# A change to a kernel

A Trainium2 kernel in Tile for eight cores. Each change is traced through the code before it is run; then its result is given, and at the end why.

## The inputs

From the reference program:

~~~python
kernel_name = 'mk_adj_resnorm_d2_adj_256_c4acf1'
~~~

The reference program's inputs, by name, type and shape, before any split over the cores:

~~~text
x: bfloat16 [128, 128, 256]
adj: bfloat16 [128, 128, 128]
L0_gnn_w_se: bfloat16 [3, 256]
L0_gnn_b_se: bfloat16 [3]
L0_gnn_conv1_w: bfloat16 [256, 256, 1]
L0_gnn_bn1_g: bfloat16 [256]
L0_gnn_bn1_b: bfloat16 [256]
L0_gnn_bn1_m: bfloat16 [256]
L0_gnn_bn1_v: bfloat16 [256]
L0_gnn_conv2_w: bfloat16 [256, 256, 17]
L0_gnn_bn2_g: bfloat16 [256]
L0_gnn_bn2_b: bfloat16 [256]
L0_gnn_bn2_m: bfloat16 [256]
L0_gnn_bn2_v: bfloat16 [256]
L0_gnn_w_msg: bfloat16 [256, 256]
L0_gnn_b_msg: bfloat16 [256]
L0_gnn_w_ih: bfloat16 [768, 512]
L0_gnn_b_ih: bfloat16 [768]
L0_gnn_w_hh: bfloat16 [768, 256]
L0_gnn_b_hh: bfloat16 [768]
L1_gnn_weight: bfloat16 [256, 256]
L1_gnn_bias: bfloat16 [256]
~~~

## The kernel

This version passes the check below.

~~~python
import concourse.bass as bass
import concourse.tile as tile
from concourse import mybir
BF = mybir.dt.bfloat16
F32 = mybir.dt.float32
AF = mybir.ActivationFunctionType
OP = mybir.AluOpType
EPS = 1e-5
LV = 2
Q = 1 << LV
MB = 128 // Q
PADM = 8 // Q
M = MB + 2 * PADM
NB = 16
GB = 4
NG = NB // GB
GROUPS = [(0, 4), (4, 4), (8, 4), (12, 2), (14, 2)]
TAPS = 17
def bitrev(v):
    r = 0
    for _ in range(LV):
        r = (r << 1) | (v & 1)
        v >>= 1
    return r
def input_shard_spec():
    a = ("core_a", "core_b", "hbm")
    return {"x": (a, None, None), "adj": (a, None, None)}
def fir_leaves(taps, phases, sub, depth):
    if depth == 0:
        return [(taps, phases[0])]
    a, b = taps[0::2], taps[1::2]
    s = [t | (b[i] if i < len(b) else frozenset()) for i, t in enumerate(a)]
    e, o = phases[0::2], phases[1::2]
    ze = e[1:] + [(e[0][0], e[0][1] + 1)]
    d0 = lambda: [sub(u, v) for u, v in zip(e, o)]
    d2 = lambda: [sub(u, v) for u, v in zip(ze, o)]
    return (fir_leaves(a, d0(), sub, depth - 1) + fir_leaves(s, o, sub, depth - 1)
            + fir_leaves(b, d2(), sub, depth - 1))
def kernel(tc, ins, outs):
    nc = tc.nc
    V, G, A, T = nc.vector, nc.gpsimd, nc.scalar, nc.tensor
    ins = {k: v[tuple(slice(None) for _ in v.shape)] for k, v in ins.items()}
    out = outs[0][:, :, :]
    x, adj = ins["x"], ins["adj"]
    groups = [list(range(8))]
    from contextlib import ExitStack
    with ExitStack() as es:
        cp = es.enter_context(tc.tile_pool(name="const", bufs=1))
        wk = es.enter_context(tc.tile_pool(name="work", bufs=2))
        w1 = es.enter_context(tc.tile_pool(name="work1", bufs=1))
        big = es.enter_context(tc.tile_pool(name="big", bufs=1))
        pcv = es.enter_context(tc.tile_pool(name="pcv", bufs=1, space=bass.MemoryType.PSUM))
        pm = es.enter_context(tc.tile_pool(name="pm", bufs=5, space=bass.MemoryType.PSUM))
        def bank(name):
            return pm.tile([128, 512], F32, name=name, tag="mm")
        def bankb(name):
            return pm.tile([128, 1024], BF, name=name, tag="mm")
        xs = [cp.tile([128, GB, 256], BF, name=f"xs{g}") for g in range(NG)]
        adjn = cp.tile([128, NB, 128], BF, name="adjn")
        w1n = cp.tile([128, 2, 256], BF, name="w1n")
        wmn = cp.tile([128, 2, 256], BF, name="wmn")
        w2n = big.tile([128, 2, 256 * TAPS], BF, name="w2n", offset=0)
        wihn = cp.tile([128, 6, 512], BF, name="wihn")
        whhn = cp.tile([128, 6, 256], BF, name="whhn")
        wL = cp.tile([128, 2, 256], BF, name="wL")
        wsen = cp.tile([3, 256], BF, name="wsen")
        rows = cp.tile([32, 128], BF, name="rows")
        bmsg = cp.tile([128, 256], BF, name="bmsg")
        bL = cp.tile([128, 256], BF, name="bL")
        bse = cp.tile([128, 3], BF, name="bse")
        S, C = nc.sync, nc.scalar
        ident = cp.tile([128, 128], BF, name="ident")
        V.memset(ident[:], 1.0)
        G.affine_select(out=ident[:], in_=ident[:], compare_op=OP.is_equal, fill=0.0, base=0,
                        pattern=[[-1, 128]], channel_multiplier=1)
        G.dma_start(out=wsen[:], in_=ins["L0_gnn_w_se"])
        r = 0
        rowof = {}
        for nm in ("bn1_g", "bn1_b", "bn1_m", "bn1_v", "bn2_g", "bn2_b", "bn2_m", "bn2_v", "b_ih", "b_hh"):
            t = ins["L0_gnn_" + nm]
            n = t.shape[0] // 128
            rowof[nm] = r
            (G, C)[r // 2 % 2].dma_start(out=rows[r:r + n, :], in_=t.rearrange("(t p) -> t p", p=128))
            r += n
        nrow = r
        def ldx(g):
            S.dma_start(out=xs[g][:], in_=x[GB * g:GB * g + GB].rearrange("b n d -> n b d"))
        ldx(0)
        S.dma_start(out=w1n[:], in_=ins["L0_gnn_conv1_w"].rearrange("(t p) i k -> p t (i k)", p=128))
        ldx(1)
        ldx(2)
        ldx(3)
        w2src = ins["L0_gnn_conv2_w"].rearrange("(t p) i k -> p t (i k)", p=128)
        def ldw2(h):
            for t in range(2):
                sl = slice(h * 128 * TAPS, (h + 1) * 128 * TAPS)
                S.dma_start(out=w2n[:, t, sl], in_=w2src[:, t, sl])
        ldw2(0)
        S.dma_start(out=wmn[:], in_=ins["L0_gnn_w_msg"].rearrange("(t p) i -> p t i", p=128))
        ldw2(1)
        S.dma_start(out=bmsg[:], in_=ins["L0_gnn_b_msg"].unsqueeze(0).to_broadcast([128, 256]))
        S.dma_start(out=bse[:], in_=ins["L0_gnn_b_se"].unsqueeze(0).to_broadcast([128, 3]))
        S.dma_start(out=adjn[:], in_=adj.rearrange("b n m -> n b m"))
        S.dma_start(out=whhn[:], in_=ins["L0_gnn_w_hh"].rearrange("(t p) i -> p t i", p=128))
        S.dma_start(out=wihn[:], in_=ins["L0_gnn_w_ih"].rearrange("(t p) i -> p t i", p=128))
        S.dma_start(out=wL[:], in_=ins["L1_gnn_weight"].rearrange("(t p) o -> p t o", p=128))
        S.dma_start(out=bL[:], in_=ins["L1_gnn_bias"].unsqueeze(0).to_broadcast([128, 256]))
        perm = cp.tile([128, 128], BF, name="perm")
        V.tensor_copy(perm[:].rearrange("p (q m) -> p q m", m=MB)[:, 0], ident[:, 0::Q])
        for q in range(1, Q):
            V.tensor_copy(perm[:].rearrange("p (q m) -> p q m", m=MB)[:, q], ident[:, bitrev(q)::Q])
        invp = cp.tile([128, 128], BF, name="invp")
        pi_ = bankb("pinv")
        T.transpose(pi_[:, 0:128], perm[:], ident[:])
        V.tensor_copy(invp[:], pi_[:, 0:128])
        mhalf = cp.tile([128, 8], F32, name="mhalf")
        V.memset(mhalf[:], -0.5)
        hp = cp.tile([128, 2, Q, NB, M], BF, name="hp")
        for kt in range(2):
            v = hp[:, kt].rearrange("p q b m -> p (q b) m")
            V.memset(v[:, :, 0:PADM], 0.0)
            V.memset(v[:, :, PADM + MB:M], 0.0)
        pv = bankb("pv")
        T.transpose(pv[:, 0:nrow], rows[0:nrow, :], ident[0:nrow, 0:nrow])
        vec = cp.tile([128, nrow], F32, name="vec")
        V.tensor_copy(vec[:], pv[:, 0:nrow])
        def vc(nm, n=2, off=0):
            return vec[:, rowof[nm] + off:rowof[nm] + off + n]
        sc = {}
        for k in ("1", "2"):
            s_ = cp.tile([128, 2], F32, name="scale" + k)
            b_ = cp.tile([128, 2], F32, name="bias" + k)
            V.tensor_scalar(s_[:], vc(f"bn{k}_v"), EPS, None, OP.add)
            G.tensor_tensor(s_[:], s_[:], mhalf[:, 0:2], OP.pow)
            V.tensor_tensor(s_[:], s_[:], vc(f"bn{k}_g"), OP.mult)
            V.tensor_tensor(b_[:], s_[:], vc(f"bn{k}_m"), OP.mult)
            V.tensor_tensor(b_[:], vc(f"bn{k}_b"), b_[:], OP.subtract)
            sc[k] = (s_, b_)
        brz = cp.tile([128, 4], F32, name="brz")
        V.tensor_tensor(brz[:], vc("b_ih", 4), vc("b_hh", 4), OP.add)
        V.tensor_scalar(brz[:, 0:2], brz[:, 0:2], 0.5, None, OP.mult)
        V.tensor_scalar(brz[:, 2:4], brz[:, 2:4], -0.5, None, OP.mult)
        evac_ctr = [0]
        def evac(o, i):
            evac_ctr[0] += 1
            if evac_ctr[0] % 2:
                A.copy(o, i)
            else:
                V.tensor_copy(o, i)
        def wtrans(dst, nat, n_ot, n_kt):
            for kt in range(n_kt):
                for o0 in range(0, n_ot, 8):
                    n = min(8, n_ot - o0)
                    p = bankb("wt")
                    for j in range(n):
                        T.transpose(p[:, 128 * j:128 * j + 128], nat[:, o0 + j, 128 * kt:128 * kt + 128], ident[:])
                    evac(dst[:, kt, 128 * o0:128 * (o0 + n)], p[:, 0:128 * n])
        w1T = cp.tile([128, 2, 256], BF, name="w1T")
        wmT = cp.tile([128, 2, 256], BF, name="wmT")
        wseT = cp.tile([128, 2, 4], BF, name="wseT")
        wihT = cp.tile([128, 4, 768], BF, name="wihT")
        whhT = cp.tile([128, 2, 768], BF, name="whhT")
        wtrans(w1T, w1n, 2, 2)
        wtrans(wmT, wmn, 2, 2)
        pse = bankb("pse")
        for kt in range(2):
            T.transpose(pse[:, 4 * kt:4 * kt + 3], wsen[:, 128 * kt:128 * kt + 128], ident[0:3, 0:3])
        V.tensor_copy(wseT[:, :, 0:3], pse[:, 0:8].rearrange("p (k c) -> p k c", c=4)[:, :, 0:3])
        xT = cp.tile([128, 2, NB * 128], BF, name="xT")
        xT2 = cp.tile([128, 2, NB * 128], BF, name="xT2")
        adjT = cp.tile([128, NB, 128], BF, name="adjT")
        nmpT = cp.tile([128, 2, NB * 128], BF, name="nmpT")
        tabL = cp.tile([128, NB, 32], BF, name="tabL")
        tabR = cp.tile([128, NB, 32], BF, name="tabR")
        RBs = [cp.tile([128, 512], BF, name=f"RB{i}") for i in range(2)]
        for t_ in RBs:
            G.memset(t_[:], 0.0)
        V.memset(tabL[:], 0.0)
        V.memset(tabR[:], 0.0)
        V.memset(tabL[:, :, 14:16], -1.0)
        V.memset(tabR[:, :, 12:14], 1.0)
        def stage_x(g):
            p = bankb("px")
            for kt in range(2):
                for b in range(GB):
                    T.transpose(p[:, 512 * kt + 128 * b:512 * kt + 128 * b + 128],
                                xs[g][:, b, 128 * kt:128 * kt + 128], perm[:])
            sl = slice(512 * g, 512 * g + 512)
            V.tensor_copy(xT[:, :, sl], p[:].rearrange("p (k c) -> p k c", k=2))
            G.tensor_scalar(xT2[:, :, sl], xT[:, :, sl], 2.0, None, OP.mult)
            for ot in range(2):
                p = bank("pc1")
                for kt in range(2):
                    T.matmul(p[:], lhsT=w1T[:, kt, 128 * ot:128 * ot + 128], rhs=xT[:, kt, sl],
                             start=(kt == 0), stop=(kt == 1))
                A.activation(hp[:, ot, :, GB * g:GB * g + GB, PADM:PADM + MB].rearrange("p q b m -> p b q m"),
                             p[:].rearrange("p (b q m) -> p b q m", q=Q, b=GB), AF.Relu,
                             bias=sc["1"][1][:, ot:ot + 1], scale=sc["1"][0][:, ot:ot + 1])
        def stage_s():
            ps = bank("ps")
            for b in range(NB):
                for kt in range(2):
                    T.matmul(ps[:, 4 * b:4 * b + 3], lhsT=xT[:, kt, 128 * b:128 * b + 128], rhs=wseT[:, kt, 0:3],
                             start=(kt == 0), stop=(kt == 1))
            s = w1.tile([128, NB, 3], F32, name="s")
            s2 = w1.tile([128, NB, 3], F32, name="s2")
            sq = w1.tile([128, NB, 1], F32, name="sq")
            V.tensor_tensor(s[:], ps[:, 0:4 * NB].rearrange("p (b c) -> p b c", c=4)[:, :, 0:3],
                            bse[:].unsqueeze(1).to_broadcast([128, NB, 3]), OP.add)
            tl, tr = tabL[:], tabR[:]
            V.tensor_copy(tr[:, :, 0:3], s[:])
            V.tensor_tensor(tr[:, :, 6:9], s[:], tr[:, :, 0:3], OP.subtract)
            V.tensor_copy(tr[:, :, 3:6], tr[:, :, 0:3])
            V.tensor_copy(tr[:, :, 9:12], tr[:, :, 6:9])
            for c, o in ((0, 0), (3, 6), (6, 0), (9, 6)):
                V.tensor_scalar(tl[:, :, c:c + 3], tr[:, :, o:o + 3], 2.0, None, OP.mult)
            V.tensor_tensor(s2[:], s[:], s[:], OP.mult)
            V.tensor_tensor(sq[:], s2[:, :, 0:1], s2[:, :, 1:2], OP.add)
            V.tensor_tensor(sq[:], sq[:], s2[:, :, 2:3], OP.add)
            V.tensor_copy(tr[:, :, 14:15], sq[:])
            V.tensor_tensor(tr[:, :, 15:16], sq[:], tr[:, :, 14:15], OP.subtract)
            V.tensor_scalar(tl[:, :, 12:14], tr[:, :, 14:16], -1.0, None, OP.mult)
        def stage_msg(g):
            ap_ = wk.tile([128, GB, Q, MB], BF, name="ap_")
            for q in range(Q):
                G.tensor_copy(ap_[:, :, q], adjn[:, GB * g:GB * g + GB, bitrev(q)::Q])
            p = bankb("pa")
            for b in range(GB):
                T.transpose(p[:, 128 * b:128 * b + 128], ap_[:, b].rearrange("p q m -> p (q m)"), ident[:])
            A.copy(adjT[:, GB * g:GB * g + GB].rearrange("p b n -> p (b n)"), p[:, 0:512])
            tl, tr = tabL[:, GB * g:GB * g + GB], tabR[:, GB * g:GB * g + GB]
            pt = bankb("pt")
            T.transpose(pt[:, 0:128], tl.rearrange("p b c -> p (b c)"), ident[:])
            T.transpose(pt[:, 128:256], tr.rearrange("p b c -> p (b c)"), invp[:])
            LT = wk.tile([128, 128], BF, name="LT")
            V.tensor_copy(LT[:], pt[:, 0:128])
            RB = RBs[g % 2]
            for b in range(GB):
                A.copy(RB[32 * b:32 * b + 32, 128 * b:128 * b + 128], pt[32 * b:32 * b + 32, 128:256])
            pd = bank("pd")
            T.matmul(pd[:], lhsT=LT[:], rhs=RB[:], start=True, stop=True)
            ex = wk.tile([128, 512], BF, name="ex")
            A.activation(ex[:], pd[:], AF.Exp)
            at = wk.tile([128, GB, 128], BF, name="at")
            G.tensor_tensor(at[:].rearrange("p b n -> p (b n)"), ex[:],
                            adjT[:, GB * g:GB * g + GB].rearrange("p b n -> p (b n)"), OP.mult)
            msg = wk.tile([128, GB, 256], BF, name="msg")
            for h in range(GB // 2):
                p = bank("pm_")
                for b2 in range(2):
                    for kt in range(2):
                        T.matmul(p[:, 256 * b2:256 * b2 + 256], lhsT=xT[:, kt, 128 * (GB * g + 2 * h + b2):128 * (GB * g + 2 * h + b2 + 1)],
                                 rhs=wmT[:, kt], start=(kt == 0), stop=(kt == 1))
                V.tensor_tensor(msg[:, 2 * h:2 * h + 2], p[:].rearrange("p (b d) -> p b d", b=2),
                                bmsg[:].unsqueeze(1).to_broadcast([128, 2, 256]), OP.add)
            V.tensor_scalar(msg[:], msg[:], 0.0, None, OP.max)
            for dt in range(2):
                p = bank("pn")
                for b in range(GB):
                    T.matmul(p[:, 128 * b:128 * b + 128], lhsT=msg[:, b, 128 * dt:128 * dt + 128],
                             rhs=at[:, b].rearrange("p (m h j) -> p j h m", h=2, j=2), start=True, stop=True)
                A.copy(nmpT[:, dt, 512 * g:512 * g + 512], p[:])
        slots = {}
        def add_slot(s):
            slots[s] = len(slots)
        for k in range(TAPS):
            add_slot(frozenset([k]))
        for k in range(0, 16, 2):
            add_slot(frozenset([k, k + 1]))
        for k in range(0, 16, 4):
            add_slot(frozenset([k, k + 2]))
        for k in range(0, 16, 4):
            add_slot(frozenset([k + 1, k + 3]))
        for k in range(0, 16, 4):
            add_slot(frozenset([k, k + 1, k + 2, k + 3]))
        NS = len(slots)
        w2T = cp.tile([128, 2, NS, 256], BF, name="w2T")
        def stage_w2(kt):
            for k0 in range(0, TAPS, 4):
                n = min(4, TAPS - k0)
                p = bankb("w2")
                for k in range(n):
                    for ot in range(2):
                        nat = w2n[:, ot].rearrange("p (i k) -> p i k", k=TAPS)
                        T.transpose(p[:, 256 * k + 128 * ot:256 * k + 128 * ot + 128],
                                    nat[:, 128 * kt:128 * kt + 128, k0 + k], ident[:])
                evac(w2T[:, kt, k0:k0 + n].rearrange("p k o -> p (k o)"), p[:, 0:256 * n])
            W = w2T[:, kt]
            V.tensor_tensor(W[:, 17:25], W[:, 0:16:2], W[:, 1:16:2], OP.add)
            V.tensor_tensor(W[:, 25:29], W[:, 0:16:4], W[:, 2:16:4], OP.add)
            G.tensor_tensor(W[:, 29:33], W[:, 1:16:4], W[:, 3:16:4], OP.add)
            V.tensor_tensor(W[:, 33:37], W[:, 17:25:2], W[:, 18:25:2], OP.add)
        sig = []
        def stage_pre(b0, nb):
            cache = {}
            n = [0]
            def ap(view):
                t, sh = view
                return t, sh
            def sub(u, v):
                key = (u, v)
                if key in cache:
                    return cache[key]
                (ku, su), (kv, sv) = u, v
                lu, lv = lens[ku] - su, lens[kv] - sv
                ln = min(lu, lv)
                sig.append(wk.tile([128, 2, nb, M], BF, name=f"sig{n[0]}"))
                k = ("s", len(sig) - 1)
                lens[k] = ln
                n[0] += 1
                (G if n[0] % 3 == 0 else V).tensor_tensor(
                    src(k)[:, :, :, 0:ln], src(ku)[:, :, :, su:su + ln], src(kv)[:, :, :, sv:sv + ln], OP.subtract)
                cache[key] = (k, 0)
                return cache[key]
            lens = {("h", p): M for p in range(Q)}
            def src(k):
                if k[0] == "h":
                    return hp[:, :, bitrev(k[1]), b0:b0 + nb, :]
                return sig[k[1]][:]
            lv = fir_leaves([frozenset([k]) for k in range(TAPS)], [(("h", p), 0) for p in range(Q)], sub, LV)
            return [(taps, lambda kt, i, k=k, sh=sh: src(k)[:, kt, :, sh + i:sh + i + MB])
                    for taps, (k, sh) in lv]
        xcT = {}
        def stage_conv(g, ot, leaves):
            b0, nb = GROUPS[g]
            W_, LW = 128 * nb, nb * MB
            cs = slice(128 * b0, 128 * b0 + W_)
            if ot == 0:
                xcT[g] = wk.tile([128, 2, W_], BF, name="xc")
            xc = xcT[g]
            pc = pcv.tile([128, 3, 512], F32, name="pc")
            m1 = wk.tile([128, 3, LW], F32, name="m1")
            u = wk.tile([128, 3, 2, LW], BF, name="u")
            for j1 in (0, 2, 1):
                for j2 in (0, 2, 1):
                    taps, view = leaves[3 * j1 + j2]
                    o = pc[:, j1, LW * j2:LW * j2 + LW].rearrange("p (b m) -> p b m", m=MB)
                    mm = [(i, kt) for kt in range(2) for i in range(len(taps))]
                    for c, (i, kt) in enumerate(mm):
                        T.matmul(o, lhsT=w2T[:, kt, slots[taps[i]], 128 * ot:128 * ot + 128],
                                 rhs=view(kt, i), start=(c == 0), stop=(c == len(mm) - 1))
                A.copy(m1[:, j1], pc[:, j1, LW:2 * LW])
                pj = pc[:, j1, 0:4 * LW].rearrange("p (h c) -> p h c", c=2 * LW)[:, :, 0:LW]
                V.tensor_tensor(u[:, j1], pj, m1[:, j1].unsqueeze(1).to_broadcast([128, 2, LW]), OP.add)
            v = wk.tile([128, W_], BF, name="v")
            vv = v[:].rearrange("p (b q m) -> p q b m", q=Q, m=MB)
            uv = u[:].rearrange("p a h (b m) -> p (a h) b m", m=MB)
            V.tensor_tensor(vv, uv[:, 0:4], uv[:, 2:6], OP.add)
            v2 = wk.tile([128, W_], BF, name="v2")
            V.scalar_tensor_tensor(v2[:], v[:], sc["2"][0][:, ot:ot + 1], xT[:, ot, cs], OP.mult, OP.add)
            A.activation(xc[:, ot], v2[:], AF.Relu, bias=sc["2"][1][:, ot:ot + 1])
        yT_t = {}
        def stage_gate(g):
            b0, nb = GROUPS[g]
            W_ = 128 * nb
            cs = slice(128 * b0, 128 * b0 + W_)
            def mm(p, c0, parts):
                ks = []
                if "h" in parts:
                    ks += [(whhT[:, kt], xT[:, kt, cs]) for kt in range(2)]
                if "i" in parts:
                    ks += [(wihT[:, 2 + kt], nmpT[:, kt, cs]) for kt in range(2)]
                    ks += [(wihT[:, kt], xcT[g][:, kt]) for kt in range(2)]
                for c, (w, r_) in enumerate(ks):
                    T.matmul(p, lhsT=w[:, c0:c0 + 128], rhs=r_, start=(c == 0), stop=(c == len(ks) - 1))
            yT = wk.tile([128, 2, W_], BF, name="yT")
            yT_t[g] = yT
            rr = wk.tile([128, 2, W_], BF, name="rr")
            zz = wk.tile([128, 2, W_], BF, name="zz")
            nn = wk.tile([128, 2, W_], BF, name="nn")
            tt = w1.tile([128, 2, W_], F32, name="tt")
            for ot in range(2):
                p = bank("pr")[:, 0:W_]
                mm(p, 128 * ot, "hi")
                A.activation(rr[:, ot], p, AF.Tanh, bias=brz[:, ot:ot + 1], scale=0.5)
                V.tensor_scalar(rr[:, ot], rr[:, ot], 0.5, 0.5, OP.mult, OP.add)
            for ot in range(2):
                p = bank("ph")[:, 0:W_]
                mm(p, 512 + 128 * ot, "h")
                V.scalar_tensor_tensor(tt[:, ot], p, vc("b_hh", 1, 4 + ot), rr[:, ot], OP.add, OP.mult)
            for ot in range(2):
                p = bank("pi")[:, 0:W_]
                mm(p, 512 + 128 * ot, "i")
                V.tensor_tensor(tt[:, ot], p, tt[:, ot], OP.add)
                A.activation(nn[:, ot], tt[:, ot], AF.Tanh, bias=vc("b_ih", 1, 4 + ot))
            for ot in range(2):
                p = bank("pz")[:, 0:W_]
                mm(p, 256 + 128 * ot, "hi")
                A.activation(zz[:, ot], p, AF.Tanh, bias=brz[:, 2 + ot:3 + ot], scale=-0.5)
            V.tensor_scalar(zz[:], zz[:], 0.5, 0.5, OP.mult, OP.add)
            V.tensor_tensor(nn[:], nn[:], xT[:, :, cs], OP.subtract)
            V.tensor_tensor(nn[:], nn[:], zz[:], OP.mult)
            V.tensor_tensor(yT[:], xT2[:, :, cs], nn[:], OP.add)
        wLc = cp.tile([128, 2, 256], BF, name="wLc")
        def stage_wL():
            ones = cp.tile([128, 128], BF, name="ones")
            V.memset(ones[:], 1.0 / 256)
            p = bank("pw")
            for kt in range(2):
                T.matmul(p[:, 0:256], lhsT=ones[:], rhs=wL[:, kt], start=(kt == 0), stop=(kt == 1))
            for kt in range(2):
                V.scalar_tensor_tensor(wLc[:, kt], p[:, 0:256], -1.0, wL[:, kt], OP.mult, OP.add)
        def rstd_of(mv, nb, name):
            ve = wk.tile([128, nb], F32, name=name + "v")
            rs = wk.tile([128, nb], F32, name=name)
            nm = wk.tile([128, nb], F32, name=name + "n")
            V.tensor_scalar(ve[:], mv[:, :, 1], EPS, None, OP.add)
            G.tensor_tensor(rs[:], ve[:], mhalf[:, 0:nb], OP.pow)
            V.scalar_tensor_tensor(nm[:], mv[:, :, 0], -1.0, rs[:], OP.mult, OP.mult)
            return rs, nm
        def stage_out(g):
            b0, nb = GROUPS[g]
            last = g == len(GROUPS) - 1
            yT = yT_t[g]
            py = bankb("py")
            for b in range(nb):
                for kt in range(2):
                    T.transpose(py[:, 256 * b + 128 * kt:256 * b + 128 * kt + 128],
                                yT[:, kt, 128 * b:128 * b + 128], ident[:])
            st = wk.tile([128, nb, 6], F32, name="st")
            mv = wk.tile([128, nb, 2], F32, name="mv")
            for b in range(nb):
                V.bn_stats(st[:, b], py[:, 256 * b:256 * b + 256])
                V.bn_aggr(mv[:, b], st[:, b])
            rs, nm = rstd_of(mv, nb, "rs")
            x1 = wk.tile([128, nb, 256], BF, name="x1")
            su = wk.tile([128, nb, 256], BF, name="su")
            for h in range(nb // 2):
                p = bank("pp")
                for b2 in range(2):
                    b = 2 * h + b2
                    for kt in range(2):
                        T.matmul(p[:, 256 * b2:256 * b2 + 256], lhsT=yT[:, kt, 128 * b:128 * b + 128],
                                 rhs=wLc[:, kt], start=(kt == 0), stop=(kt == 1))
                for b2 in range(2):
                    b = 2 * h + b2
                    A.activation(su[:, b], p[:, 256 * b2:256 * b2 + 256], AF.Copy, scale=rs[:, b:b + 1])
                    A.activation(x1[:, b], py[:, 256 * b:256 * b + 256], AF.Identity, bias=nm[:, b:b + 1],
                                 scale=rs[:, b:b + 1])
                (V if last else G).tensor_tensor(x1[:, 2 * h:2 * h + 2], x1[:, 2 * h:2 * h + 2],
                                                 bL[:].unsqueeze(1).to_broadcast([128, 2, 256]), OP.add)
            st2 = wk.tile([128, nb, 6], F32, name="st2")
            mv2 = wk.tile([128, nb, 2], F32, name="mv2")
            oN = wk.tile([128, nb, 256], BF, name="oN")
            for h in range(nb // 2):
                p = bank("po")
                for b2 in range(2):
                    b = 2 * h + b2
                    T.matmul(p[:, 256 * b2:256 * b2 + 256], lhsT=adjT[:, b0 + b], rhs=su[:, b],
                             start=True, stop=False)
                    T.matmul(p[:, 256 * b2:256 * b2 + 256], lhsT=invp[:], rhs=x1[:, b],
                             start=False, stop=True)
                for b2 in range(2):
                    b = 2 * h + b2
                    V.bn_stats(st2[:, b], p[:, 256 * b2:256 * b2 + 256])
                    V.bn_aggr(mv2[:, b], st2[:, b])
                rs2, nm2 = rstd_of(mv2[:, 2 * h:2 * h + 2], 2, "rt")
                for b2 in range(2):
                    b = 2 * h + b2
                    A.activation(oN[:, b], p[:, 256 * b2:256 * b2 + 256], AF.Identity, bias=nm2[:, b2:b2 + 1],
                                 scale=rs2[:, b2:b2 + 1])
            ev = big.tile([128, 8, nb * 256], BF, name=f"ev{nb}", offset=0)
            with tc.collective(replica_groups=groups, shared_outs=[ev[:]], sems=1) as cc:
                (recv,) = cc.sems
                cc.remote_dma_broadcast_einops(ev[:], oN[:].rearrange("p b d -> p (b d)"), remote_sem=recv,
                                               repeat="R p f -> S p R f")
                cc.wait_inc(recv, 16, acquire=[ev[:]])
            dst = out.rearrange("(r b) n d -> r n b d", r=8)
            for r in range(8):
                S.dma_start(out=dst[r, :, b0:b0 + nb], in_=ev[:, r].rearrange("p (b d) -> p b d", b=nb))
        for g in range(NG):
            stage_x(g)
        stage_w2(0)
        stage_w2(1)
        n = len(GROUPS)
        lv = {0: stage_pre(*GROUPS[0])}
        stage_s()
        stage_conv(0, 0, lv[0])
        stage_msg(0)
        stage_conv(0, 1, lv[0])
        stage_msg(1)
        wtrans(whhT, whhn, 6, 2)
        wtrans(wihT, wihn, 6, 4)
        stage_wL()
        for g in range(n):
            if g + 1 < n:
                lv[g + 1] = stage_pre(*GROUPS[g + 1])
                stage_conv(g + 1, 0, lv[g + 1])
            stage_gate(g)
            if g + 1 < n:
                stage_conv(g + 1, 1, lv[g + 1])
            if g < 2:
                stage_msg(g + 2)
            stage_out(g)
~~~

## The check

Each version is built for the chip and then run in the instruction-level simulator with its race detector on. The run must end, and the outputs must be finite and agree with the reference within bounds. A version can fail by a data race, a semaphore race, a deadlock, NaN or inf, wrong values, a read of memory that it has not written, or a refusal by the build. The simulator fills memory that was never written with NaN and refuses most reads of bytes that still belong to an earlier tile. Tile gives a tile its slot at its first write; tiles of one tag take their slots in the order in which the code first writes them, while other ready work may be reordered; a deadlock over slots is found when the kernel is built.

## Change 1, to the kernel above

~~~diff
--- before.py
+++ after.py
@@ -49,7 +49,7 @@
         wk = es.enter_context(tc.tile_pool(name="work", bufs=2))
         w1 = es.enter_context(tc.tile_pool(name="work1", bufs=1))
         big = es.enter_context(tc.tile_pool(name="big", bufs=1))
-        pcv = es.enter_context(tc.tile_pool(name="pcv", bufs=1, space=bass.MemoryType.PSUM))
+        pcv = es.enter_context(tc.tile_pool(name="pcv", bufs=3, space=bass.MemoryType.PSUM))
         pm = es.enter_context(tc.tile_pool(name="pm", bufs=5, space=bass.MemoryType.PSUM))
         def bank(name):
             return pm.tile([128, 512], F32, name=name, tag="mm")
@@ -80,7 +80,7 @@
             t = ins["L0_gnn_" + nm]
             n = t.shape[0] // 128
             rowof[nm] = r
-            (G, C)[r // 2 % 2].dma_start(out=rows[r:r + n, :], in_=t.rearrange("(t p) -> t p", p=128))
+            C.dma_start(out=rows[r:r + n, :], in_=t.rearrange("(t p) -> t p", p=128))
             r += n
         nrow = r
         def ldx(g):
@@ -120,26 +120,25 @@
             v = hp[:, kt].rearrange("p q b m -> p (q b) m")
             V.memset(v[:, :, 0:PADM], 0.0)
             V.memset(v[:, :, PADM + MB:M], 0.0)
-        pv = bankb("pv")
-        T.transpose(pv[:, 0:nrow], rows[0:nrow, :], ident[0:nrow, 0:nrow])
         vec = cp.tile([128, nrow], F32, name="vec")
-        V.tensor_copy(vec[:], pv[:, 0:nrow])
+        sc = {k: (cp.tile([128, 2], F32, name="scale" + k), cp.tile([128, 2], F32, name="bias" + k)) for k in "12"}
+        brz = cp.tile([128, 4], F32, name="brz")
         def vc(nm, n=2, off=0):
             return vec[:, rowof[nm] + off:rowof[nm] + off + n]
-        sc = {}
-        for k in ("1", "2"):
-            s_ = cp.tile([128, 2], F32, name="scale" + k)
-            b_ = cp.tile([128, 2], F32, name="bias" + k)
-            V.tensor_scalar(s_[:], vc(f"bn{k}_v"), EPS, None, OP.add)
-            G.tensor_tensor(s_[:], s_[:], mhalf[:, 0:2], OP.pow)
-            V.tensor_tensor(s_[:], s_[:], vc(f"bn{k}_g"), OP.mult)
-            V.tensor_tensor(b_[:], s_[:], vc(f"bn{k}_m"), OP.mult)
-            V.tensor_tensor(b_[:], vc(f"bn{k}_b"), b_[:], OP.subtract)
-            sc[k] = (s_, b_)
-        brz = cp.tile([128, 4], F32, name="brz")
-        V.tensor_tensor(brz[:], vc("b_ih", 4), vc("b_hh", 4), OP.add)
-        V.tensor_scalar(brz[:, 0:2], brz[:, 0:2], 0.5, None, OP.mult)
-        V.tensor_scalar(brz[:, 2:4], brz[:, 2:4], -0.5, None, OP.mult)
+        def stage_vec():
+            pv = bankb("pv")
+            T.transpose(pv[:, 0:nrow], rows[0:nrow, :], ident[0:nrow, 0:nrow])
+            V.tensor_copy(vec[:], pv[:, 0:nrow])
+            for k in ("1", "2"):
+                s_, b_ = sc[k]
+                V.tensor_scalar(s_[:], vc(f"bn{k}_v"), EPS, None, OP.add)
+                G.tensor_tensor(s_[:], s_[:], mhalf[:, 0:2], OP.pow)
+                V.tensor_tensor(s_[:], s_[:], vc(f"bn{k}_g"), OP.mult)
+                V.tensor_tensor(b_[:], s_[:], vc(f"bn{k}_m"), OP.mult)
+                V.tensor_tensor(b_[:], vc(f"bn{k}_b"), b_[:], OP.subtract)
+            V.tensor_tensor(brz[:], vc("b_ih", 4), vc("b_hh", 4), OP.add)
+            V.tensor_scalar(brz[:, 0:2], brz[:, 0:2], 0.5, None, OP.mult)
+            V.tensor_scalar(brz[:, 2:4], brz[:, 2:4], -0.5, None, OP.mult)
         evac_ctr = [0]
         def evac(o, i):
             evac_ctr[0] += 1
@@ -160,12 +159,11 @@
         wseT = cp.tile([128, 2, 4], BF, name="wseT")
         wihT = cp.tile([128, 4, 768], BF, name="wihT")
         whhT = cp.tile([128, 2, 768], BF, name="whhT")
-        wtrans(w1T, w1n, 2, 2)
-        wtrans(wmT, wmn, 2, 2)
-        pse = bankb("pse")
-        for kt in range(2):
-            T.transpose(pse[:, 4 * kt:4 * kt + 3], wsen[:, 128 * kt:128 * kt + 128], ident[0:3, 0:3])
-        V.tensor_copy(wseT[:, :, 0:3], pse[:, 0:8].rearrange("p (k c) -> p k c", c=4)[:, :, 0:3])
+        def stage_wse():
+            pse = bankb("pse")
+            for kt in range(2):
+                T.transpose(pse[:, 4 * kt:4 * kt + 3], wsen[:, 128 * kt:128 * kt + 128], ident[0:3, 0:3])
+            V.tensor_copy(wseT[:, :, 0:3], pse[:, 0:8].rearrange("p (k c) -> p k c", c=4)[:, :, 0:3])
         xT = cp.tile([128, 2, NB * 128], BF, name="xT")
         xT2 = cp.tile([128, 2, NB * 128], BF, name="xT2")
         adjT = cp.tile([128, NB, 128], BF, name="adjT")
@@ -187,7 +185,9 @@
                                 xs[g][:, b, 128 * kt:128 * kt + 128], perm[:])
             sl = slice(512 * g, 512 * g + 512)
             V.tensor_copy(xT[:, :, sl], p[:].rearrange("p (k c) -> p k c", k=2))
-            G.tensor_scalar(xT2[:, :, sl], xT[:, :, sl], 2.0, None, OP.mult)
+            G.tensor_scalar(xT2[:, :, sl], xT[:, :, sl], 2.0, 0.0, OP.mult, OP.add)
+        def stage_c1(g):
+            sl = slice(512 * g, 512 * g + 512)
             for ot in range(2):
                 p = bank("pc1")
                 for kt in range(2):
@@ -196,6 +196,7 @@
                 A.activation(hp[:, ot, :, GB * g:GB * g + GB, PADM:PADM + MB].rearrange("p q b m -> p b q m"),
                              p[:].rearrange("p (b q m) -> p b q m", q=Q, b=GB), AF.Relu,
                              bias=sc["1"][1][:, ot:ot + 1], scale=sc["1"][0][:, ot:ot + 1])
+        msgs = {}
         def stage_s():
             ps = bank("ps")
             for b in range(NB):
@@ -254,6 +255,9 @@
                 V.tensor_tensor(msg[:, 2 * h:2 * h + 2], p[:].rearrange("p (b d) -> p b d", b=2),
                                 bmsg[:].unsqueeze(1).to_broadcast([128, 2, 256]), OP.add)
             V.tensor_scalar(msg[:], msg[:], 0.0, None, OP.max)
+            msgs[g] = (msg, at)
+        def stage_nmp(g):
+            msg, at = msgs[g]
             for dt in range(2):
                 p = bank("pn")
                 for b in range(GB):
@@ -328,19 +332,19 @@
             if ot == 0:
                 xcT[g] = wk.tile([128, 2, W_], BF, name="xc")
             xc = xcT[g]
-            pc = pcv.tile([128, 3, 512], F32, name="pc")
             m1 = wk.tile([128, 3, LW], F32, name="m1")
             u = wk.tile([128, 3, 2, LW], BF, name="u")
             for j1 in (0, 2, 1):
+                pc = pcv.tile([128, 512], F32, name="pc")
                 for j2 in (0, 2, 1):
                     taps, view = leaves[3 * j1 + j2]
-                    o = pc[:, j1, LW * j2:LW * j2 + LW].rearrange("p (b m) -> p b m", m=MB)
+                    o = pc[:, LW * j2:LW * j2 + LW].rearrange("p (b m) -> p b m", m=MB)
                     mm = [(i, kt) for kt in range(2) for i in range(len(taps))]
                     for c, (i, kt) in enumerate(mm):
                         T.matmul(o, lhsT=w2T[:, kt, slots[taps[i]], 128 * ot:128 * ot + 128],
                                  rhs=view(kt, i), start=(c == 0), stop=(c == len(mm) - 1))
-                A.copy(m1[:, j1], pc[:, j1, LW:2 * LW])
-                pj = pc[:, j1, 0:4 * LW].rearrange("p (h c) -> p h c", c=2 * LW)[:, :, 0:LW]
+                A.copy(m1[:, j1], pc[:, LW:2 * LW])
+                pj = pc[:, 0:4 * LW].rearrange("p (h c) -> p h c", c=2 * LW)[:, :, 0:LW]
                 V.tensor_tensor(u[:, j1], pj, m1[:, j1].unsqueeze(1).to_broadcast([128, 2, LW]), OP.add)
             v = wk.tile([128, W_], BF, name="v")
             vv = v[:].rearrange("p (b q m) -> p q b m", q=Q, m=MB)
@@ -350,6 +354,7 @@
             V.scalar_tensor_tensor(v2[:], v[:], sc["2"][0][:, ot:ot + 1], xT[:, ot, cs], OP.mult, OP.add)
             A.activation(xc[:, ot], v2[:], AF.Relu, bias=sc["2"][1][:, ot:ot + 1])
         yT_t = {}
+        gst = {}
         def stage_gate(g):
             b0, nb = GROUPS[g]
             W_ = 128 * nb
@@ -368,7 +373,7 @@
             rr = wk.tile([128, 2, W_], BF, name="rr")
             zz = wk.tile([128, 2, W_], BF, name="zz")
             nn = wk.tile([128, 2, W_], BF, name="nn")
-            tt = w1.tile([128, 2, W_], F32, name="tt")
+            tt = wk.tile([128, 2, W_], F32, name="tt")
             for ot in range(2):
                 p = bank("pr")[:, 0:W_]
                 mm(p, 128 * ot, "hi")
@@ -378,6 +383,9 @@
                 p = bank("ph")[:, 0:W_]
                 mm(p, 512 + 128 * ot, "h")
                 V.scalar_tensor_tensor(tt[:, ot], p, vc("b_hh", 1, 4 + ot), rr[:, ot], OP.add, OP.mult)
+            gst[g] = (mm, yT, rr, zz, nn, tt, cs, W_)
+        def stage_gate2(g):
+            mm, yT, rr, zz, nn, tt, cs, W_ = gst[g]
             for ot in range(2):
                 p = bank("pi")[:, 0:W_]
                 mm(p, 512 + 128 * ot, "i")
@@ -408,6 +416,7 @@
             G.tensor_tensor(rs[:], ve[:], mhalf[:, 0:nb], OP.pow)
             V.scalar_tensor_tensor(nm[:], mv[:, :, 0], -1.0, rs[:], OP.mult, OP.mult)
             return rs, nm
+        ost = {}
         def stage_out(g):
             b0, nb = GROUPS[g]
             last = g == len(GROUPS) - 1
@@ -439,6 +448,10 @@
                                  scale=rs[:, b:b + 1])
                 (V if last else G).tensor_tensor(x1[:, 2 * h:2 * h + 2], x1[:, 2 * h:2 * h + 2],
                                                  bL[:].unsqueeze(1).to_broadcast([128, 2, 256]), OP.add)
+            ost[g] = (x1, su)
+        def stage_outb(g):
+            b0, nb = GROUPS[g]
+            x1, su = ost[g]
             st2 = wk.tile([128, nb, 6], F32, name="st2")
             mv2 = wk.tile([128, nb, 2], F32, name="mv2")
             oN = wk.tile([128, nb, 256], BF, name="oN")
@@ -468,27 +481,49 @@
             dst = out.rearrange("(r b) n d -> r n b d", r=8)
             for r in range(8):
                 S.dma_start(out=dst[r, :, b0:b0 + nb], in_=ev[:, r].rearrange("p (b d) -> p b d", b=nb))
-        for g in range(NG):
-            stage_x(g)
-        stage_w2(0)
-        stage_w2(1)
         n = len(GROUPS)
-        lv = {0: stage_pre(*GROUPS[0])}
-        stage_s()
-        stage_conv(0, 0, lv[0])
-        stage_msg(0)
-        stage_conv(0, 1, lv[0])
-        stage_msg(1)
-        wtrans(whhT, whhn, 6, 2)
-        wtrans(wihT, wihn, 6, 4)
-        stage_wL()
-        for g in range(n):
-            if g + 1 < n:
-                lv[g + 1] = stage_pre(*GROUPS[g + 1])
-                stage_conv(g + 1, 0, lv[g + 1])
-            stage_gate(g)
-            if g + 1 < n:
-                stage_conv(g + 1, 1, lv[g + 1])
-            if g < 2:
-                stage_msg(g + 2)
-            stage_out(g)
+        lv = {}
+        with tc.manual_schedule(engines={mybir.EngineType.PE}):
+            stage_x(0)
+            wtrans(w1T, w1n, 2, 2)
+            stage_x(1)
+            stage_vec()
+            stage_c1(0)
+            stage_x(2)
+            stage_c1(1)
+            stage_x(3)
+            stage_c1(2)
+            stage_c1(3)
+            stage_wse()
+            stage_s()
+            stage_w2(0)
+            wtrans(wmT, wmn, 2, 2)
+            stage_w2(1)
+            lv[0] = stage_pre(*GROUPS[0])
+            stage_conv(0, 0, lv[0])
+            stage_msg(0)
+            wtrans(whhT, whhn, 6, 2)
+            stage_conv(0, 1, lv[0])
+            stage_nmp(0)
+            wtrans(wihT, wihn, 6, 4)
+            stage_wL()
+            nm = 1
+            for g in range(n):
+                if g + 1 < n:
+                    lv[g + 1] = stage_pre(*GROUPS[g + 1])
+                    stage_conv(g + 1, 0, lv[g + 1])
+                if g:
+                    stage_out(g - 1)
+                if nm < NG:
+                    stage_msg(nm)
+                stage_gate(g)
+                if g + 1 < n:
+                    stage_conv(g + 1, 1, lv[g + 1])
+                if g:
+                    stage_outb(g - 1)
+                if nm < NG:
+                    stage_nmp(nm)
+                    nm += 1
+                stage_gate2(g)
+            stage_out(n - 1)
+            stage_outb(n - 1)
~~~

### Trace

1. Hunks in order.
- `pcv` goes from bufs=1 to bufs=3.
- The `rows` loads all go on the scalar queue.
- The `vec`, `sc` and `brz` tiles are made early and filled in `stage_vec`.
- `pse` moves to `stage_wse`. The `w1T` and `wmT` transposes move to the bottom.
- `xT2` gets `2.0, 0.0, mult, add`. conv1 splits off as `stage_c1`.
- `stage_msg` splits into msg and nmp, passing `msg, at`.
- `pc` becomes `[128, 512]`, one per `j1`.
- The gate splits through `gst`, and `tt` moves from `w1` to `wk`.
- The output stage splits through `ost` (`x1, su`).
- The driver is reordered under `manual_schedule` for PE.

2. PSUM space. Before, `pc` was 3*512*4 = 6144 bytes, 3 banks with 1 buffer, plus 5 banks for tag `mm`: 8. Now `pc` is 2048 bytes, 1 bank with 3 buffers, plus 5: 8. It fits the 8 banks exactly.

3. SBUF space. `tt` is 2*512*4 = 4096 bytes. Moving it from one buffer to two adds 4096, so the total needs adding up, with sizes rounded to 32 bytes.
- const loads: xs 8192, adjn 4096, w1n 1024, wmn 1024, wihn 6144, whhn 3072, wL 1024, wsen 512, rows 256, bmsg 512, bL 512, bse 32. That is 26400.
- ident, perm and invp 768, mhalf 32, hp 2*4*16*36*2 = 9216, vec 128, scales and biases 128, brz 32: 36704.
- w1T and wmT 2048, wseT 32, wihT 6144, whhT 3072: 48000.
- xT and xT2 16384, adjT 4096, nmpT 8192, tabs 2048, RBs 2048: 80768.
- w2T has 17+8+4+4+4 = 37 slots: 2*37*256*2 = 37888, giving 118656. wLc and ones add 1280: 119936.
- big: w2n is 17408 and ev4 is 16384, both at offset 0: 17408. Running total 137344.
- work, one buffer: ap_, LT, ex, at and msg 5376. Ten sig tiles (4 at the first level, 2 for each of 3 children) of 576: 5760. xc, m1, u, v and v2: 2048+1536+1536+1024+1024 = 7168. yT, rr, zz and nn 8192. tt 4096. The small statistics tiles 448. x1, su and oN 6144. Sum 37184, doubled 74368.
- work1: 192+192+64 = 448.

The total is 212160. The Trainium skill's SBUF page gives about 208 KiB usable, about 212,800. It leaves about 650 bytes: tight, but inside, unless the builder holds more constants than the code shows.

4. The new `pc` indices. With nb=4, LW=128: `pc[:, 0:4 * LW]` is 0:512, the whole tile. The split with c=256 and `[:, :, 0:LW]` reads 0:128 and 256:384, which are j2=0 and j2=2. `m1` reads 128:256, j2=1. All three are written before the reads. With nb=2, LW=64: blocks 0:64 and 128:192, and the middle 64:128. Nothing unwritten is read.

5. Can the `start` flags of three groups in one bank lose a partial sum? `start=(c == 0)` clears written-bits over the whole bank, but each j2 group ends with its `stop` before the next begins, and a clear leaves data alone. PE runs in program order. The sums stay.

6. Does a later `pc` collide with an evacuation? j1=0, 2 and 1 now take three separate banks. The fourth `pc` must wait until the copy to `m1` and the add into `u` have released the first. Those depend on `m1` and `u` slots (two each), freed by V's `vv` add of an earlier conv. No later PE work is in that chain.

7. Who writes before the first read in the new order?
- `stage_x(0)` needs xs0 and perm, both issued above it.
- `wtrans(w1T...)` precedes `stage_c1(0)`, and so does `stage_vec`, which fills `vec`, `sc` and `brz`.
- hp pads are memset earlier, and all four c1 calls precede `stage_pre`.
- `stage_wse` precedes `stage_s`, which needs xT of all four groups; stage_x(3) is before it. Column 3 of `wseT` is not read: `rhs=wseT[:, kt, 0:3]`.
- `wtrans(wmT...)` precedes `stage_msg(0)`.
- whhT, wihT and wLc are done before the loop.
- `ps` column 3 of each four is unwritten and excluded by `[:, :, 0:3]`.

8. nmpT against the gates. nmp(0) comes before the loop. g=0: msg(1), gate(0) reads nmpT batches 0-3, then nmp(1). g=1: msg(2), gate(1) reads 4-7, then nmp(2). g=2: msg(3), gate(2) reads 8-11, then nmp(3). g=3 and g=4 read 12-15, written. In g=3 `nm` is 4, so both guards are false. adjT for outb(g-1) is written by the msg of the same batches earlier.

9. Name capture. The driver sets `nm = 1` in the kernel scope, where `for nm in` lived. `vc` takes `nm` as its parameter and `rstd_of` assigns its own local, so neither sees the integer. `mm` saved in `gst` closes over its own `g`, so `xcT[g]` is right in gate2. `sc` has keys "1" and "2" from the string.

10. Slots of two-buffer tags across the split stages.
- xc: conv(g+1,0) writes the second buffer while xc[g] lives until gate2(g), the end of iteration g. conv(g+2,0) comes after that.
- yT: made in gate(g), first written in gate2(g). It is read by out(g) in iteration g+1, and by out(4) after the loop. yT(g+2) is first written at the end of iteration g+2, after out(g).
- tt and rr: gate(g+2) follows gate2(g).
- msg and at: msg(k+2) follows nmp(k).
- x1 and su: out(g+2) follows outb(g).
- sig: pre(g+2) reuses those of group g, last read by conv(g,1), one iteration earlier.

No tile is asked for before its predecessor's last reader in code order.

11. Can the fixed PE order deadlock over the five `mm` banks? Every `mm` tile is first written by PE, so slot order equals PE order. In out with nb=4, `py` is held until the x1 activations, while 2 `pp` tiles come and go: three live at most. The x1 activation needs `rs`, which comes from `bn_stats` on py. In msg, pa, pt, pd and two pm_ are each drained by ops on earlier data. `RB` rewriting waits on pd of g-2, already earlier on PE. No backward edge appears.

12. ev over w2n. stage_w2(0) and stage_w2(1) precede the first outb, and the collective with `shared_outs=[ev[:]]` and `wait_inc(recv, 16)` is unchanged. All cores run one order, g=0 to 4. The later outb calls follow the earlier output DMAs by tile dependency, as the collective declares ev. Whether the collective puts anything on PE inside `manual_schedule` is not in the printed lines.

13. Operands. G `tensor_scalar` with two immediates reads and writes SBUF, so no PSUM on GpSimd. x*2+0 keeps the values. The `rows` loads on the scalar queue are plain bf16, with no cast. The transposes into bf16 banks are unchanged.

14. Weighing. No fault was found. The riskiest new accesses are the work tiles kept across stages, above all yT. They close on `stage_gate2(g)` standing last in the iteration, with `stage_out(g - 1)` in the next. What remains is the margin of about 650 bytes and the unseen behaviour of the manual schedule. The forecast is that it passes.

Verdict before the run: it passes the check (chance of passing: 82 in 100).

### Result

The version passed the check.

## Why change 1 passed

A near version read memory that it had not written, or went out of bounds:

~~~text
concourse.bass_interp.WorkerFailure: Worker process crashed during simulation: 1 (exit code 1), 2 (exit code 1), 3 (exit code 1), 4 (exit code 1), 5 (exit code 1), 6 (exit code 1), 7 (exit code 1), 8 (exit code 1)
Worker 1 raised RuntimeError: Attempt to read data for sbuf tensor bias1_177 (id: 29) accessed memory that's uninitialized
(The other workers' errors are in this exception's `raised`, and on stderr.)
~~~

From that version to this one:

~~~diff
--- before.py
+++ after.py
@@ -488,6 +488,6 @@
             wtrans(w1T, w1n, 2, 2)
             stage_x(1)
+            stage_vec()
             stage_c1(0)
-            stage_vec()
             stage_x(2)
             stage_c1(1)
~~~

It holds because every tile that the change fills late is still written before its first reader in code order. The easiest place to break was `sc`. Its tiles are now created near the top but written only inside `stage_vec`, while `stage_c1(0)` passes `bias=sc["1"][1][:, ot:ot + 1]` and the matching scale to its Relu. In the driver, `stage_vec()` stands directly before `stage_c1(0)`, so the activation comes after the writes and is made to wait for them.

The near version had the same two calls the other way round. Its message names `bias1_177`, the bias tile that this activation reads. A dependency is drawn from accesses already traced. With no earlier writer there is nothing to wait for, and the read finds memory that was never written. `scale1` is exposed in the same way, though the message names only the bias.

The rule comes from the message together with Tile's tracking in code order: creating a tile writes nothing, and only the call that fills it, placed earlier, protects the reader. In the kernel before the change, the fill code stood inline above `stage_x`, which held conv1, so no call order could miss it. `brz` and the second pair in `sc` have later readers. What the near version's order would do on a chip was not run.

The trace in hindsight. The forecast was right. Step 7 decided it: "`stage_vec`, which fills `vec`, `sc` and `brz`" before `stage_c1(0)`.

Two steps are false in detail. Step 6 has `m1` and `u` both "freed by V's `vv` add of an earlier conv"; `m1` is last read by the `u[:, j1]` add, and only `u` by `vv`. Step 10 puts the last read of the sig tiles "one iteration earlier"; `stage_pre` for g+2 runs in iteration g+1 and conv(g,1) in iteration g-1, two earlier. Neither alters its conclusion.

The space sum recounts to 212160 of about 212,800 bytes, about 650 left. The pass settles the doubts about that margin and the fixed PE order. Step 12 rested on unprinted collective behaviour.

To carry over. When inline setup becomes a function while its tiles stay created early, find the first call that reads each tile and check that the filling call stands before it in the driver.
